# Load, zeroing and store DMAs re-split and re-timed: weight and bias lanes in the distance attention, accumulator clearing, and the shifted-position stores of the relative attention

A Trainium2 kernel in raw Bass, reviewed for correctness before it was run.

## The reference

~~~python
import numpy as np
import jax
import jax.numpy as jnp
def _softmax(x, axis=-1):
    return jax.nn.softmax(x, axis=axis)
def _gelu(x):
    return jax.nn.gelu(x, approximate=True)
def _silu(x):
    return jax.nn.silu(x)
def _sigmoid(x):
    return jax.nn.sigmoid(x)
def _layernorm(x, axis=-1, eps=1e-05):
    m = jnp.mean(x, axis=axis, keepdims=True)
    v = jnp.var(x, axis=axis, keepdims=True)
    return (x - m) / jnp.sqrt(v + eps)
def _scatter_add(tgt, idx, src, axis=0):
    return tgt.at[idx].add(src)
def _segment_sum(src, seg, n):
    return jax.ops.segment_sum(src, seg, n)
kernel_name = 'mk_seq_postln_d2_jaxref_r8_db907c'
def setup_inputs(seed: int=0):
    np.random.seed(seed)
    _w = jnp.asarray
    def _L0_attn_setup():
        import jax, jax.numpy as jnp
        import numpy as np
        HEADS = 16
        DIMS = [64, 64, 64, 64]
        EPS = 0.0001
        P_POW = 2
        def _cdist(Q, K):
            q2 = jnp.sum(Q * Q, axis=-1)
            k2 = jnp.sum(K * K, axis=-1)
            qk = jnp.einsum('hbtd,hbsd->hbts', Q, K)
            d2 = q2[..., :, None] + k2[..., None, :] - 2.0 * qk
            return jnp.sqrt(jnp.maximum(d2, 0.0))
        key = jax.random.key(seed)
        ks = jax.random.split(key, 4)
        b, t, d_in = (2, 256, 128)
        d_proj = HEADS * sum(DIMS)
        X = jax.random.normal(ks[0], (b, t, d_in), dtype=jnp.float32)
        W_in = jax.random.normal(ks[1], (d_in, d_proj), dtype=jnp.float32) * d_in ** (-0.5)
        b_in = jnp.zeros((d_proj,), dtype=jnp.float32)
        W_out = jax.random.normal(ks[2], (HEADS * DIMS[2], d_in), dtype=jnp.float32) * (HEADS * DIMS[2]) ** (-0.5)
        b_out = jnp.zeros((d_in,), dtype=jnp.float32)
        return {'X': X, 'W_in': W_in, 'b_in': b_in, 'W_out': W_out, 'b_out': b_out}
    _L0_attn_in = _L0_attn_setup()
    def _L0_ffn_setup():
        import jax, jax.numpy as jnp
        import numpy as np
        CAP_FACTOR = 1.5
        key = jax.random.key(seed)
        ks = jax.random.split(key, 6)
        E, S, D, M = (48, 4, 128, 128)
        K = D // S
        x = jax.random.normal(ks[0], (4, 512, D), dtype=jnp.float32)
        Wr = jax.random.normal(ks[1], (E, D), dtype=jnp.float32) * 0.02
        W1 = jax.random.normal(ks[2], (E, S, D, M), dtype=jnp.float32) * (1.0 / np.sqrt(D))
        b1 = jnp.zeros((E, S, M), dtype=jnp.float32)
        W2 = jax.random.normal(ks[3], (E, S, M, K), dtype=jnp.float32) * (1.0 / np.sqrt(M))
        b2 = jnp.zeros((E, S, K), dtype=jnp.float32)
        return {'x': x, 'Wr': Wr, 'W1': W1, 'b1': b1, 'W2': W2, 'b2': b2}
    _L0_ffn_in = _L0_ffn_setup()
    def _L1_attn_setup():
        import jax, jax.numpy as jnp
        import numpy as np
        import math
        D = 128
        H = 16
        DH = D // H
        def sinusoidal_pe(length, d):
            pos = jnp.arange(length, dtype=jnp.float32)[:, None]
            div = jnp.exp(jnp.arange(0, d, 2, dtype=jnp.float32) * (-math.log(10000.0) / d))
            ang = pos * div
            return jnp.stack([jnp.sin(ang), jnp.cos(ang)], axis=-1).reshape(length, d)
        def _relative_shift(pos_score):
            B, Hh, S1, S2 = pos_score.shape
            padded = jnp.concatenate([jnp.zeros((B, Hh, S1, 1), pos_score.dtype), pos_score], axis=-1)
            padded = padded.reshape(B, Hh, S2 + 1, S1)
            return padded[:, :, 1:].reshape(B, Hh, S1, S2)
        key = jax.random.key(seed)
        ks = jax.random.split(key, 12)
        s = 0.02
        x = jax.random.normal(ks[0], (2, 256, D), dtype=jnp.float32)
        return {'x': x, 'ln_g': jnp.ones((D,), jnp.float32), 'ln_b': jnp.zeros((D,), jnp.float32), 'Wq': jax.random.normal(ks[1], (D, D), jnp.float32) * s, 'bq': jnp.zeros((D,), jnp.float32), 'Wk': jax.random.normal(ks[2], (D, D), jnp.float32) * s, 'bk': jnp.zeros((D,), jnp.float32), 'Wv': jax.random.normal(ks[3], (D, D), jnp.float32) * s, 'bv': jnp.zeros((D,), jnp.float32), 'Wp': jax.random.normal(ks[4], (D, D), jnp.float32) * s, 'Wo': jax.random.normal(ks[5], (D, D), jnp.float32) * s, 'bo': jnp.zeros((D,), jnp.float32), 'u_bias': jax.random.normal(ks[6], (H, DH), jnp.float32) * 0.05, 'v_bias': jax.random.normal(ks[7], (H, DH), jnp.float32) * 0.05}
    _L1_attn_in = _L1_attn_setup()
    def _L1_ffn_setup():
        import jax, jax.numpy as jnp
        import numpy as np
        B, S, D, E = (4, 512, 128, 8)
        key = jax.random.key(seed)
        ks = jax.random.split(key, 6)
        scale = 1.0 / np.sqrt(D)
        return {'tokens': jax.random.normal(ks[0], (B, S, D), dtype=jnp.float32), 'gate_w': jax.random.normal(ks[1], (D, E), dtype=jnp.float32) * scale, 'w0': jax.random.normal(ks[2], (D, D), dtype=jnp.float32) * scale, 'b0': jax.random.normal(ks[3], (D,), dtype=jnp.float32) * 0.01, 'w1': jax.random.normal(ks[4], (D, D), dtype=jnp.float32) * scale, 'b1': jax.random.normal(ks[5], (D,), dtype=jnp.float32) * 0.01}
    _L1_ffn_in = _L1_ffn_setup()
    _d = {'L0_attn_X': _L0_attn_in['X'], 'L0_attn_W_in': _L0_attn_in['W_in'], 'L0_attn_b_in': _L0_attn_in['b_in'], 'L0_attn_W_out': _L0_attn_in['W_out'], 'L0_attn_b_out': _L0_attn_in['b_out'], 'L0_ffn_Wr': _L0_ffn_in['Wr'], 'L0_ffn_W1': _L0_ffn_in['W1'], 'L0_ffn_b1': _L0_ffn_in['b1'], 'L0_ffn_W2': _L0_ffn_in['W2'], 'L0_ffn_b2': _L0_ffn_in['b2'], 'L1_attn_ln_g': _L1_attn_in['ln_g'], 'L1_attn_ln_b': _L1_attn_in['ln_b'], 'L1_attn_Wq': _L1_attn_in['Wq'], 'L1_attn_bq': _L1_attn_in['bq'], 'L1_attn_Wk': _L1_attn_in['Wk'], 'L1_attn_bk': _L1_attn_in['bk'], 'L1_attn_Wv': _L1_attn_in['Wv'], 'L1_attn_bv': _L1_attn_in['bv'], 'L1_attn_Wp': _L1_attn_in['Wp'], 'L1_attn_Wo': _L1_attn_in['Wo'], 'L1_attn_bo': _L1_attn_in['bo'], 'L1_attn_u_bias': _L1_attn_in['u_bias'], 'L1_attn_v_bias': _L1_attn_in['v_bias'], 'L1_ffn_gate_w': _L1_ffn_in['gate_w'], 'L1_ffn_w0': _L1_ffn_in['w0'], 'L1_ffn_b0': _L1_ffn_in['b0'], 'L1_ffn_w1': _L1_ffn_in['w1'], 'L1_ffn_b1': _L1_ffn_in['b1']}
    _x0 = _d['L0_attn_X']
    _d['L0_attn_X'] = jax.random.normal(jax.random.fold_in(jax.random.key(seed), 1), (8, 512, 128), dtype=_x0.dtype)
    del _x0
    return _d
def reference(L0_attn_X, L0_attn_W_in, L0_attn_b_in, L0_attn_W_out, L0_attn_b_out, L0_ffn_Wr, L0_ffn_W1, L0_ffn_b1, L0_ffn_W2, L0_ffn_b2, L1_attn_ln_g, L1_attn_ln_b, L1_attn_Wq, L1_attn_bq, L1_attn_Wk, L1_attn_bk, L1_attn_Wv, L1_attn_bv, L1_attn_Wp, L1_attn_Wo, L1_attn_bo, L1_attn_u_bias, L1_attn_v_bias, L1_ffn_gate_w, L1_ffn_w0, L1_ffn_b0, L1_ffn_w1, L1_ffn_b1):
    def _L0_attn_ref(X, W_in, b_in, W_out, b_out):
        import jax, jax.numpy as jnp
        import numpy as np
        HEADS = 16
        DIMS = [64, 64, 64, 64]
        EPS = 0.0001
        P_POW = 2
        def _cdist(Q, K):
            q2 = jnp.sum(Q * Q, axis=-1)
            k2 = jnp.sum(K * K, axis=-1)
            qk = jnp.einsum('hbtd,hbsd->hbts', Q, K)
            d2 = q2[..., :, None] + k2[..., None, :] - 2.0 * qk
            return jnp.sqrt(jnp.maximum(d2, 0.0))
        b, t, _ = X.shape
        P = X @ W_in + b_in
        P = P.reshape(b, t, HEADS, sum(DIMS))
        P = jnp.transpose(P, (2, 0, 1, 3))
        splits = np.cumsum(DIMS)[:-1]
        Q, K, V, G = jnp.split(P, splits, axis=-1)
        W = jnp.power(EPS + _cdist(Q, K), -P_POW)
        W = W / (EPS + jnp.sum(W, axis=-1, keepdims=True))
        A = jnp.einsum('hbts,hbse->hbte', W, V)
        H = G * A
        H = jnp.transpose(H, (1, 2, 0, 3)).reshape(b, t, HEADS * DIMS[2])
        return H @ W_out + b_out
    def _L0_ffn_ref(x, Wr, W1, b1, W2, b2):
        import jax, jax.numpy as jnp
        import numpy as np
        CAP_FACTOR = 1.5
        orig_shape = x.shape
        D = x.shape[-1]
        E = Wr.shape[0]
        xf = x.reshape(-1, D)
        T = xf.shape[0]
        cap = int(CAP_FACTOR * T / E)
        logits = xf @ Wr.T
        vals, idx = jax.lax.top_k(logits.T, cap)
        w = jax.nn.softmax(vals, axis=-1)
        xg = xf[idx]
        h = jax.nn.gelu(jnp.einsum('ecd,esdm->ecsm', xg, W1) + b1[:, None], approximate=False)
        y = jnp.einsum('ecsm,esmk->ecsk', h, W2) + b2[:, None]
        y = y.reshape(E, cap, D) * w[..., None]
        out = jnp.zeros_like(xf).at[idx.reshape(-1)].add(y.reshape(-1, D))
        return out.reshape(orig_shape)
    def _L1_attn_ref(x, ln_g, ln_b, Wq, bq, Wk, bk, Wv, bv, Wp, Wo, bo, u_bias, v_bias):
        import jax, jax.numpy as jnp
        import numpy as np
        import math
        D = 128
        H = 16
        DH = D // H
        def sinusoidal_pe(length, d):
            pos = jnp.arange(length, dtype=jnp.float32)[:, None]
            div = jnp.exp(jnp.arange(0, d, 2, dtype=jnp.float32) * (-math.log(10000.0) / d))
            ang = pos * div
            return jnp.stack([jnp.sin(ang), jnp.cos(ang)], axis=-1).reshape(length, d)
        def _relative_shift(pos_score):
            B, Hh, S1, S2 = pos_score.shape
            padded = jnp.concatenate([jnp.zeros((B, Hh, S1, 1), pos_score.dtype), pos_score], axis=-1)
            padded = padded.reshape(B, Hh, S2 + 1, S1)
            return padded[:, :, 1:].reshape(B, Hh, S1, S2)
        B, S, Dm = x.shape
        dh = Dm // H
        scale = dh ** (-0.5)
        pe = sinusoidal_pe(S, Dm)
        mu = jnp.mean(x, axis=-1, keepdims=True)
        var = jnp.var(x, axis=-1, keepdims=True)
        xn = (x - mu) / jnp.sqrt(var + 1e-05) * ln_g + ln_b
        q = (xn @ Wq + bq).reshape(B, S, H, dh)
        k = (xn @ Wk + bk).reshape(B, S, H, dh)
        v = (xn @ Wv + bv).reshape(B, S, H, dh)
        p = (pe @ Wp).reshape(S, H, dh)
        content = jnp.einsum('bihd,bjhd->bhij', q + u_bias, k)
        pos = jnp.einsum('bihd,jhd->bhij', q + v_bias, p)
        pos = _relative_shift(pos)
        attn = jax.nn.softmax((content + pos) * scale, axis=-1)
        head = jnp.einsum('bhij,bjhd->bihd', attn, v).reshape(B, S, Dm)
        return head @ Wo + bo
    def _L1_ffn_ref(tokens, gate_w, w0, b0, w1, b1):
        import jax, jax.numpy as jnp
        import numpy as np
        B, S, D, E = (4, 512, 128, 8)
        b, s, d = tokens.shape
        logits = jnp.einsum('bsd,de->bse', tokens, gate_w)
        weights = jax.nn.softmax(logits, axis=-1)
        topk_w, topk_idx = jax.lax.top_k(weights, 2)
        x = tokens.reshape(b * s, d)
        fw = topk_w.reshape(b * s, 2)
        fidx = topk_idx.reshape(b * s, 2)
        e0 = jax.nn.silu(x @ w0.T + b0)
        e1 = jax.nn.silu(x @ w1.T + b1)
        m0 = (fidx[:, 0:1] == 0).astype(x.dtype)
        m1 = (fidx[:, 1:2] == 1).astype(x.dtype)
        out = e0 * fw[:, 0:1] * m0 + e1 * fw[:, 1:2] * m1
        return out.reshape(b, s, d)
    x = L0_attn_X
    x = _layernorm(x + _L0_attn_ref(x, L0_attn_W_in, L0_attn_b_in, L0_attn_W_out, L0_attn_b_out), axis=-1)
    x = _layernorm(x + _L0_ffn_ref(x, L0_ffn_Wr, L0_ffn_W1, L0_ffn_b1, L0_ffn_W2, L0_ffn_b2), axis=-1)
    x = _layernorm(x + _L1_attn_ref(x, L1_attn_ln_g, L1_attn_ln_b, L1_attn_Wq, L1_attn_bq, L1_attn_Wk, L1_attn_bk, L1_attn_Wv, L1_attn_bv, L1_attn_Wp, L1_attn_Wo, L1_attn_bo, L1_attn_u_bias, L1_attn_v_bias), axis=-1)
    x = _layernorm(x + _L1_ffn_ref(x, L1_ffn_gate_w, L1_ffn_w0, L1_ffn_b0, L1_ffn_w1, L1_ffn_b1), axis=-1)
    return x
_drawn_inputs = setup_inputs
def setup_inputs(seed=0):
    import zlib
    import numpy as np
    out = dict(_drawn_inputs(seed))
    spreads = {'L0_attn_b_in': (0.0, 0.1),
     'L0_attn_b_out': (0.0, 0.1),
     'L0_ffn_b1': (0.0, 2.0),
     'L0_ffn_b2': (0.0, 2.0),
     'L1_attn_ln_g': (1.0, 0.6),
     'L1_attn_ln_b': (0.0, 0.8),
     'L1_attn_bq': (0.0, 0.8),
     'L1_attn_bk': (0.0, 2.0),
     'L1_attn_bv': (0.0, 0.305),
     'L1_attn_bo': (0.0, 0.1)}
    factors = {'L0_ffn_Wr': 6.324,
     'L0_ffn_W1': 6.742,
     'L0_ffn_W2': 5.988,
     'L1_attn_Wq': 8.0,
     'L1_attn_Wk': 8.0,
     'L1_attn_Wv': 5.742,
     'L1_attn_Wp': 8.0,
     'L1_attn_u_bias': 8.0,
     'L1_attn_v_bias': 8.0,
     'L1_ffn_b0': 64.0,
     'L1_ffn_b1': 64.0}
    for name, (base, spread) in spreads.items():
        noise = np.random.default_rng([zlib.crc32(name.encode()), seed]).standard_normal(out[name].shape)
        drawn = base * np.exp(spread * noise) if base else spread * noise
        out[name] = jnp.asarray(drawn.astype(out[name].dtype))
    for name, factor in factors.items():
        out[name] = (out[name] * factor).astype(out[name].dtype)
    return out
~~~

## The kernel before

This version passed the check below.

Parts that the change does not touch are left out, as marked.

~~~python
from collections import deque
from contextlib import ExitStack
import numpy as np
import concourse.bass as bass
from concourse import mybir
ALU = mybir.AluOpType
ACT = mybir.ActivationFunctionType
F32 = mybir.dt.float32
U32 = mybir.dt.uint32
AX_X = mybir.AxisListType.X
P = 128
LN_EPS = 1e-5
POW_EPS = 1e-4
class Line:
    def __init__(self, name, new_sem, in_order=False):
        self.name, self.new_sem, self.in_order, self.last = name, new_sem, in_order, None
        self.queue, self.waited = [], {}
        self.stage("start")
    def stage(self, stage):
        self.sem, self.count = self.new_sem(f"{self.name}_{stage}"), 0
    def wait(self, *tickets):
        for t in tickets:
            if t is None:
                continue
            sem, value = t
            if self.waited.get(sem.name, 0) < value:
                self.waited[sem.name] = value
                self.queue.append(lambda e, s=sem, v=value: e.wait_ge(s, v))
    def do(self, emit, *needs, signal=True):
        self.wait(*needs, self.last if self.in_order else None)
        if not signal:
# ... lines 32 to 34 left out
        sem = self.sem
        self.queue.append(lambda e: emit(e).then_inc(sem, 1))
        self.last = (sem, self.count)
        return self.last
    def dma(self, lane, out, in_, *needs):
        self.wait(*needs)
        lane.total += 16
        self.queue.append(lambda e: e.dma_start(out, in_).then_inc(lane.sem, 16))
        return (lane.sem, lane.total)
    def play(self, engine):
        for step in self.queue:
            step(engine)
class Lane:
    def __init__(self, sem):
        self.sem, self.total = sem, 0
class Machine:
    def __init__(self, nc, ctx):
        self.nc, self.ctx = nc, ctx
        self.pe = Line("pe", self.semaphore)
        self.act = Line("act", self.semaphore)
        self.dve = Line("dve", self.semaphore)
        self.pool = Line("pool", self.semaphore, in_order=True)
        self.sp = Line("sp", self.semaphore)
        self.stage_ctx = None
    def semaphore(self, name):
        return self.ctx.enter_context(self.nc.semaphore(name))
    def lane(self, name):
        return Lane(self.semaphore(name))
    def sb(self, name, shape, dt=F32):
        return self.ctx.enter_context(self.nc.sbuf_tensor(name, shape, dt))
    def stage_sb(self, name, shape, dt=F32):
        return self.stage_ctx.enter_context(self.nc.sbuf_tensor(name, shape, dt))
# ... lines 67 to 69 left out
    def close_stage(self):
        lines = (self.pe, self.act, self.dve, self.pool)
        last = [(line.sem, line.count) for line in lines if line.count]
        for line in lines + (self.sp,):
            line.wait(*[t for t in last if t[0] is not line.sem])
            line.wait(*[t for t in last if t[0] is line.sem])
    def matmul(self, out, lhsT, rhs, *needs, start=True, stop=True, signal=True):
        return self.pe.do(lambda e: e.matmul(out, lhsT, rhs, start=start, stop=stop), *needs, signal=signal)
    def transpose(self, out, in_, ident, *needs, signal=True):
        return self.pe.do(lambda e: e.transpose(out, in_, ident), *needs, signal=signal)
    def activate(self, out, in_, func, *needs, **kw):
        return self.act.do(lambda e: e.activation(out, in_, func, **kw), *needs)
    def load_table(self, name):
        self.act.do(lambda e: e.preload_act_table_set(name), signal=False)
    def scalar_op(self, line, out, in_, s1, s2, op0, op1, *needs):
        if op1 is None:
# ... lines 86 to 113 left out
def inverse_deviation(m, tmp, n, t):
    _, mv, lg, rstd = tmp[0:4]
    t = m.activate(lg[:, 0:n], mv[:, 0:n, 1], ACT.Ln, t, m.k["ready"], bias=m.k["eps"][:, 1:2])
    return m.activate(rstd[:, 0:n], lg[:, 0:n], ACT.Exp, t, scale=-0.5, bias=m.k["eps"][:, 2:3])
def normalise_rows(m, x, out, tmp, n, t, *needs):
    mv, rstd = tmp[1], tmp[3]
# ... lines 120 to 127 left out
def distance_attention(m, d, x1):
    B, T, D = d["X"].shape
    H, E = 16, 64
    G = 4
    NG = H // G
    NT = T // P
    sb = m.stage_sb
    k = m.k
    W = sb("a_W_in", [P, 4, H, E])
    Wo = sb("a_W_out", [P, H // 2, D])
    brow = sb("a_b_rows", [4 * H, E])
    bcol = sb("a_b_cols", [P, H // 2, 4])
    bk2 = sb("a_bk_m2", [P, H // 2])
    bv = sb("a_bv", [P, H, E])
    bo = sb("a_bo", [P, D])
    pick = sb("a_pick", [P, 2, 32])
    X = sb("a_X", [P, 2, NT, D])
    XT = sb("a_XT", [P, T])
    QA = sb("a_QA", [E + 2, 2, G, T])
    KA = sb("a_KA", [E + 2, 2, G, T])
    GT = sb("a_GT", [P, 3, 2, T])
    V = sb("a_V", [P, 2, NT, G, E])
    SQ = sb("a_SQ", [P, 2, 2, T])
    sums_out = sb("a_sums_out", [P, T])
    S = sb("a_S", [P, 2, G, NT, T])
    W2 = sb("a_W2", [P, 2, T])
    WS = sb("a_WS", [P, G, T])
    RR = sb("a_RR", [P, 2, T])
    HT = sb("a_HT", [P, H // 2, T])
    tmp = ln_buffers(sb, "a_ln", NT)
    score_ps, pv_ps, prj_ps = m.ps[0:2], m.ps[2], m.ps[3]
    l_w, l_b, l_x = m.lane("a_l_w"), m.lane("a_l_b"), [m.lane(f"a_l_x{i}") for i in range(2)]
    m.sp.dma(l_x[0], X[:, 0, :, :], d["X"][0].rearrange("(n p) d -> p n d", p=P))
    t_x = [(l_x[0].sem, l_x[0].total), None]
    m.sp.dma(l_b, brow[:, :], d["b_in"].rearrange("(r e) -> r e", e=E))
    m.sp.dma(l_b, bv[:, :, :], d["b_in"].rearrange("(a h c e) -> a h c e", a=1, h=H, c=4)[:, :, 2, :]
             .broadcast_to([P, H, E]))
    m.sp.dma(l_b, bo[:, :], d["b_out"].rearrange("(a e) -> a e", a=1).broadcast_to([P, D]))
    t_b = (l_b.sem, l_b.total)
    for c in range(4):
        m.sp.dma(l_w, W[:, c, :, :], d["W_in"].rearrange("p (h c e) -> p h c e", h=H, c=4)[:, :, c, :])
    m.sp.dma(l_w, Wo[:, :, :], d["W_out"].rearrange("(q p) n -> p q n", p=P))
    t_w = (l_w.sem, l_w.total)
    t = m.memset(m.pool, pick[:, :, :], 0.0)
    m.pool.wait(t)
    for odd in range(2):
        half = slice(E * odd, E * odd + E)
        m.memset(m.pool, pick[half, 0, odd:odd + 1], 1.0)
        m.memset(m.pool, pick[half, 1, odd:odd + 1], 0.25)
    m.memset(m.pool, QA[E:E + 2, :, :, :], 1.0)
    m.memset(m.pool, KA[E:E + 2, :, :, :], 1.0)
    t_const = (m.pool.sem, m.pool.count)
    t = m.transpose(prj_ps[0:E, 0, 0:4 * H], brow[:, :], k["ident"][0:4 * H, 0:4 * H], t_b, k["ready"])
    src = prj_ps[0:E, 0, 0:4 * H].rearrange("p (q o c) -> p o q c", o=2, c=4)
    m.copy(m.dve, bcol[0:E, :, :], src[:, 0], t)
    t = m.copy(m.dve, bcol[E:P, :, :], src[:, 1])
    t_bc = m.scalar_op(m.dve, bk2[:, :], bcol[:, :, 1], -2.0, None, ALU.mult, None, t)
    prj_free = [t_bc, None]
    turn = {"prj": 1, "score": 0}
    score_free = [None, None]
    pv_free = [None, None]
    xT_ready, xT_used = {}, {}
    row_lane, rows_sent, rows_summed = [m.lane("a_l_q2"), m.lane("a_l_k2")], [None, None], [None]
    squared, projected, scored, values_ready = [None, None], {}, {}, {}
    S_used = [None, None]
    unit_ready, d2_done, w_done, pv_done = {}, {}, {}, {}
    gt_used = {}
    ht_used = [None]
# ... lines 196 to 200 left out
        return i, prj_ps[:, i, :], prj_free[i]
    def load_x(b):
        if b < B and b > 0:
            t_x[b % 2] = m.sp.dma(l_x[b % 2], X[:, b % 2, :, :], d["X"][b].rearrange("(n p) d -> p n d", p=P),
                                  x_used.get(b - 2))
    def transpose_x(b):
        i, bank, free = prj_bank()
        for n in range(NT):
            t = m.transpose(bank[:, n * P:(n + 1) * P], X[:, b % 2, n, :], k["ident"][:, :], t_x[b % 2], free,
                            k["ready"], signal=n == NT - 1)
        xT_ready[b] = m.copy(m.dve, XT[:, :], bank, t, xT_used.get(b - 1))
        prj_free[i] = xT_ready[b]
    def project_pair(u, pr, parts=(0, 1, 3)):
        b, g = divmod(u, NG)
        s = u % 2
        q = 2 * g + pr
        for part in parts:
            i, bank, free = prj_bank()
            t = m.matmul(bank, W[:, part, 2 * q:2 * q + 2, :], XT[:, :], t_w, xT_ready[b], free)
            if part == 3:
                gate_ready[u, pr] = m.scalar_op(m.dve, GT[:, u % 3, pr, :], bank, bcol[:, q, 3:4], None, ALU.add, None,
                                                t, t_bc, gt_used.get(u - 3))
                prj_free[i] = gate_ready[u, pr]
                continue
            dst = (QA, KA)[part]
            for odd in range(2):
                rows = slice(E * odd, E * odd + E)
                if part == 0:
                    v = m.scalar_op(m.dve, QA[0:E, s, 2 * pr + odd, :], bank[rows, :], bcol[rows, q, 0:1], None,
                                    ALU.add, None, t, t_bc, scored.get(u - 2))
                else:
                    v = m.scalar_op(m.dve, KA[0:E, s, 2 * pr + odd, :], bank[rows, :], -2.0, bk2[rows, q:q + 1],
                                    ALU.mult, ALU.add, t, t_bc, scored.get(u - 2))
            projected[u] = prj_free[i] = v
            for odd in range(2):
                src = dst[0:E, s, 2 * pr + odd, :]
                squared[part] = m.tensor_op((m.pool, m.dve)[part], SQ[E * odd:E * odd + E, part, pr, :], src, src,
                                            ALU.mult, v, rows_summed[0])
    def square_rows(u):
        s = u % 2
        i, bank, free = prj_bank()
        for part in range(2):
            for pr in range(2):
                at = 32 * (2 * part + pr)
                t = m.matmul(bank[at:at + 32, :], pick[:, part, :], SQ[:, part, pr, :], squared[part], t_const, free)
        rows_summed[0] = t
        t = prj_free[i] = m.copy(m.dve, sums_out[:, :], bank, t, *rows_sent)
        for part, dst in ((0, QA), (1, KA)):
            row = E + part
            for pr in range(2):
                at = 32 * (2 * part + pr)
                rows_sent[part] = m.sp.dma(row_lane[part],
                                           dst[row:row + 1, s, 2 * pr:2 * pr + 2, :].rearrange("a g t -> a (g t)"),
                                           sums_out[at:at + 2, :], t, t_const, scored.get(u - 2))
        unit_ready[u] = (projected[u], *rows_sent)
    def values(u):
        b, g = divmod(u, NG)
        s = u % 2
        for half in range(2):
            i, bank, free = prj_bank()
            for n in range(2):
                t = m.matmul(bank[:, n * G * E:(n + 1) * G * E], XT[:, (2 * half + n) * P:(2 * half + n + 1) * P],
                             W[:, 2, G * g:G * g + G, :], t_w, xT_ready[b], free, signal=n == 1)
            xT_used[b] = t
            src = bank.rearrange("p (n g e) -> p n g e", n=2, g=G)
            bias = bv[:, G * g:G * g + G, :].unsqueeze(1).broadcast_to([P, 2, G, E])
            t = m.tensor_op(m.dve, V[:, s, 2 * half:2 * half + 2, :, :], src, bias, ALU.add, t, t_b, pv_done.get(u - 2))
            prj_free[i] = t
        values_ready[u] = t
    def distances(u, h, between):
        s = u % 2
        for half in range(2):
            i = turn["score"]
            turn["score"] = 1 - i
            ps = score_ps[i]
            for n in range(2):
                sl = 2 * half + n
                t = m.matmul(ps[:, n, :], KA[:, s, h, sl * P:(sl + 1) * P], QA[:, s, h, :], *unit_ready[u],
                             score_free[i], signal=n == 1)
            v = m.scalar_op(m.dve, S[:, s, h, 2 * half:2 * half + 2, :], ps[:, :, :], 0.0, None, ALU.max, None,
                            t, S_used[s])
            score_free[i] = v
            scored[u] = t
            if half == 0 and between:
                between.popleft()()
        flat = S[:, s, h, :, :].rearrange("p n t -> p (n t)")
        d2_done[u, h] = m.activate(flat, flat, ACT.Sqrt, v, bias=k["eps"][:, 2:3])
        if between:
            between.popleft()()
    def weights(u, h):
        s = u % 2
        flat = S[:, s, h, :, :].rearrange("p n t -> p (n t)")
        t = m.activate(flat, flat, ACT.Ln, d2_done[u, h], k["ready"], bias=k["eps"][:, 0:1])
        w_done[u, h] = m.activate(flat, flat, ACT.Exp, t, scale=-2.0, bias=k["eps"][:, 2:3])
    def sum_tiles(u, h):
        s = u % 2
        m.tensor_op(m.pool, W2[:, :, :], S[:, s, h, 0:2, :], S[:, s, h, 2:4, :], ALU.add, w_done[u, h])
        ws_done[u, h] = m.tensor_op(m.pool, WS[:, h, :], W2[:, 0, :], W2[:, 1, :], ALU.add, ws_used[h])
    def apply_pair(u, pr):
        b, g = divmod(u, NG)
        s = u % 2
        values, sums = pv_ps[:, 0, :], pv_ps[:, 1, :]
        rows = [slice(0, E), slice(E, P)]
        heads = (2 * pr, 2 * pr + 1)
        for n in range(NT):
            for odd, h in enumerate(heads):
                t = m.matmul(values[rows[odd], :], V[:, s, n, h, :], S[:, s, h, n, :], w_done[u, h], values_ready[u],
                             pv_free[0], start=n == 0, stop=n == NT - 1, signal=n == NT - 1)
        pv_done[u] = t
        for odd, h in enumerate(heads):
            c = m.matmul(sums[rows[odd], :], k["ones"][:, 0:E], WS[:, h, :], ws_done[u, h], pv_free[1])
            ws_used[h] = c
        S_used[s] = c
        v = m.tensor_op(m.dve, HT[:, 2 * g + pr, :], values, GT[:, u % 3, pr, :], ALU.mult, t, gate_ready[u, pr],
                        ht_used[0])
        gt_used[u] = pv_free[0] = v
        to_divide[u, pr] = (v, c)
    def divide_pair(u, pr):
        v, c = to_divide[u, pr]
        a = m.activate(RR[:, pr, :], pv_ps[:, 1, :], ACT.Ln, c, rr_used[pr], bias=k["eps"][:, 0:1])
        pv_free[1] = a
        inverse[u, pr] = m.activate(RR[:, pr, :], RR[:, pr, :], ACT.Exp, a, scale=-1.0, bias=k["eps"][:, 2:3])
    def normalise_pair(u, pr):
        ht = HT[:, 2 * (u % NG) + pr, :]
        rr_used[pr] = ht_ready[0] = m.tensor_op(m.dve, ht, ht, RR[:, pr, :], ALU.mult, inverse[u, pr],
                                                to_divide[u, pr][0])
    to_divide, gate_ready, inverse = {}, {}, {}
    rr_used, ht_ready, ws_used, ws_done = [None, None], [None], [None] * G, {}
    def finish_batch(b):
        Y = X[:, b % 2]
        for n in range(NT):
            t_xb = m.tensor_op(m.pool, Y[:, n, :], Y[:, n, :], bo[:, :], ALU.add, t_b, t_x[b % 2], xT_ready[b])
        i, bank, free = prj_bank()
        for n in range(NT):
            for q in range(H // 2):
                t = m.matmul(bank[:, n * P:(n + 1) * P], HT[:, q, n * P:(n + 1) * P], Wo[:, q, :], ht_ready[0], free,
                             start=q == 0, stop=q == H // 2 - 1, signal=q == H // 2 - 1 and n == NT - 1)
        ht_used[0] = t
        v = m.tensor_op(m.dve, Y, bank.rearrange("p (n c) -> p n c", n=NT), Y, ALU.add, t, t_xb)
        prj_free[i] = v
        moments[0] = row_moments(m, Y, tmp, NT, v)
    def normalise_batch(b):
        o = x1[:, b * NT:(b + 1) * NT, :]
        r = x_used[b] = normalise_rows(m, X[:, b % 2], o, tmp, NT, inverse_deviation(m, tmp, NT, moments[0]))
        load_x(b + 2)
        rows = slice(b * T, (b + 1) * T)
        m.sp.dma(out_lane[0], m.x1_dram[rows, :].rearrange("(n p) d -> p n d", p=P), o, r)
        m.sp.dma(out_lane[1], m.acc_dram[0][rows, :].rearrange("(n p) d -> p n d", p=P), o, r)
    moments = [None]
    units = B * NG
    load_x(1)
    transpose_x(0)
    project_pair(0, 0)
    project_pair(0, 1)
    square_rows(0)
    values(0)
    for u in range(units + 2):
        now, before, after = u < units, 0 < u <= units, u + 1 < units
        ended = u - 2 if u >= 2 and (u - 2) % NG == NG - 1 else None
        between = deque()
        if after:
            if (u + 1) % NG == 0:
                between.append(lambda: transpose_x((u + 1) // NG))
            for pr in range(2):
                for part in (0, 1, 3):
                    between.append(lambda pr=pr, part=part: project_pair(u + 1, pr, (part,)))
        if u >= 2:
            between.insert(min(1, len(between)), lambda: normalise_pair(u - 2, 1))
        if before:
            for h in range(G):
                sum_tiles(u - 1, h)
        if now:
            for h in range(G):
                distances(u, h, between)
            m.load_table("natural_log_exp_and_others")
        while between:
# ... lines 377 to 396 left out
        if now:
            weights(u, 2)
            weights(u, 3)
    m.x1_stored = [(l.sem, l.total) for l in out_lane]
def route(m, d, x1):
    E, D = d["Wr"].shape
    T = x1.shape[1] * P
    C = int(1.5 * T / E)
    HALF = T // 2
# ... lines 406 to 410 left out
    L = sb("r_L", [P, HALF])
# ... lines 412 to 432 left out
    t_off = m.memset(m.dve, off[64:P, :], float(HALF))
    x1T_ready, free = [], [w, None]
    for q in range(T // 512):
        bank = ps[0][:, q % 2, :]
# ... lines 437 to 476 left out
NACC = 4
def experts(m, d, beside):
    E, NS, D, M = d["W1"].shape
    K = d["W2"].shape[3]
    k, sb = m.k, m.stage_sb
    NB = 8
# ... lines 483 to 506 left out
    def load_weights(e):
        i = e % NB
        m.sp.wait(w_used.get(e - NB))
        m.sp.dma(l_w[i], W1[:, i, :, :], d["W1"][e].rearrange("s d m -> d s m"))
        t_w[e] = m.sp.dma(l_w[i], W2[:, i, :, :], d["W2"][e].rearrange("s m k -> m s k"))
    def gather(e):
        i = e % NB
        m.pool.wait(m.routed, *m.x1_stored, xg_used.get(e - NB))
        lane = l_g[i]
        lane.total += 16
        m.pool.queue.append(lambda g, e=e, i=i, lane=lane: g.indirect_dma_start(
            xg[:, i, :], None, m.x1_dram[:, :], bass.IndirectOffsetOnAxis(m.token[:, e:e + 1], 0)).then_inc(lane.sem, 16))
        t_g[e] = (lane.sem, lane.total)
    evac = {}
# ... lines 521 to 549 left out
    def scatter(e):
# ... lines 551 to 556 left out
        lane = l_s[j]
        m.pool.wait(v, y_sent.get(e - NACC), *m.x1_stored, m.zeroed)
        lane.total += 16
        m.pool.queue.append(lambda g, e=e, j=j, lane=lane: g.indirect_dma_start(
            m.acc_dram[j][:, :], bass.IndirectOffsetOnAxis(m.token[:, e:e + 1], 0), y[:, j, :], None,
            compute_op=ALU.add).then_inc(lane.sem, 16))
        y_sent[e] = (lane.sem, lane.total)
    act_done = {}
# ... lines 565 to 611 left out
def relative_attention(m, d, dffn, out, x1):
    B, T, D, H = 8, 512, 128, 16
    DH = D // H
    NT = T // P
    HB = H // 2
    SCALE = float(DH) ** -0.5
    LEFT = [(0, 0, 3), (1, 3, 2), (2, 5, 1)]
    RIGHT = [(0, 0), (1, 1), (2, 2), (0, 3), (1, 4), (0, 5)]
    ROWS = 6 * DH
# ... lines 621 to 627 left out
    PART = sb("c_PART", [P, 3, 3, T], BF16)
    RES = sb("c_RES", [P, 3, T])
    QU = sb("c_QU", [P, 2, HB, T], BF16)
    QV = sb("c_QV", [P, 2, HB, T], BF16)
    KR = sb("c_KR", [P, 2, HB // 2, T], BF16)
    PR = sb("c_PR", [P, H // 2, T], BF16)
    V = sb("c_V", [P, 2, NT, H, 32])
# ... lines 635 to 689 left out
    def send_parts(n):
        for j, part in enumerate((0, 1, 2, 0, 1, 0) if n == 2 else (0, 0, 0, 1, 1, 2)):
            part_sent[n] = m.sp.dma(stack_lane, stack_rows(n)[j], PART[:, n, part, :], low[n], sent_read[0])
        return part_sent[n]
    def stack_half(n, half, odd):
        v = m.stack_dram[n].rearrange("(q o r) t -> o r q t", o=2, r=ROWS)[odd]
        return v[:, half * (HB // 2):(half + 1) * (HB // 2), :]
    t = m.matmul(j_ps, Wp[:, :], peT[:, :], t_in, st["j"])
    m.memset(m.dve, cols[:, 5:6], 0.0)
    m.act.wait((m.dve.sem, m.dve.count))
    m.dve.wait((m.dve.sem, m.dve.count))
    st["j"] = split_high(j_ps, t, (2, cols[:, 5:6]))
    split_middle(2)
# ... lines 703 to 714 left out
    XN = sb("c_XN", [P, NT, D])
    XNT = sb("c_XNT", [P, T])
    NU, NK = 2, 3
    U = sb("c_U", [P, NU, NT, T + 1])
    SK = sb("c_SK", [P, NK, NT, T])
    TS = x1.rearrange("p (s n r) d -> p s n (r d)", s=2, n=NT)
    MX = sb("c_MX", [P, 2, NT])
    EX = sb("c_EX", [P, 2, NT, T])
    OT = sb("c_OT", [P, T])
    RS = sb("c_RS", [P, NT])
    HD = sb("c_HD", [P, 2, NT, H, DH])
    HDT = sb("c_HDT", [P, T])
    Y = sb("c_Y", [P, NT, D])
# ... lines 728 to 730 left out
    z = m.memset(m.pool, U[:, :, :, 0:1], 0.0)
    l_store = [m.lane(f"c_l_store{i}") for i in range(NU)]
    l_fetch = [m.lane(f"c_l_fetch{i}") for i in range(NK)]
    l_stack = [m.lane(f"c_l_stack{i}") for i in range(2)]
    stored, fetched, sk_used = {}, {}, {}
    ts_ready, ts_used, ex_ready, pv_done, hd_used = {}, {}, {}, {}, [None, None]
    stacks, sent, v_ready, users = {}, {}, {}, {}
    def prepare(b):
# ... lines 739 to 742 left out
        yield
        r = normalise_rows(m, x, XN, tmp, NT, t, st.get("xn"))
        yield
        for n in range(NT):
            t = m.transpose(j_ps[:, n * P:(n + 1) * P], XN[:, n, :], k["ident"][:, :], r, st["j"], signal=n == NT - 1)
        st["xn"] = t
        st["j"] = xt = m.scalar_op(m.dve, XNT[:, :], j_ps, cols[:, 3:4], cols[:, 4:5], ALU.mult, ALU.add, t, cols_ready,
                                   st.get("xnt"))
        yield
        t = m.matmul(j_ps, Wq[:, :], XNT[:, :], xt, st["j"])
# ... lines 753 to 766 left out
        for n in range(NT):
            t = m.matmul(j_ps[:, n * P:(n + 1) * P], XNT[:, n * P:(n + 1) * P], Wv[:, :], st["j"], signal=n == NT - 1)
        st["xnt"] = t
        st["j"] = v_ready[b] = m.tensor_op(
            m.dve, V[:, b % 2, :, :, 0:DH], j_ps.rearrange("p (n h e) -> p n h e", n=NT, h=H),
            bv[:, :].rearrange("p (h e) -> p h e", h=H).unsqueeze(1).broadcast_to([P, NT, H, DH]), ALU.add, t,
            users.get((b - 2, "pv")), z)
        yield
        sent[b] = send_parts(2)
        yield
    def load_stacks(c):
        b, half = divmod(c, 2)
        i = c % 2
        used = [stack_used.get((c - 2, kind)) for kind in ("pos", "content")]
        for odd in range(2):
            rs = slice(64 * odd, 64 * odd + ROWS)
            for tile, n, step in ((QV, 1, 2), (QU, 0, 2), (KR, 2, 1)):
                dst = tile[rs, i, odd:HB:2, :] if step == 2 else tile[rs, i, :, :]
                t = m.sp.dma(l_stack[i], dst, stack_half(n, half, odd), sent[b], z, *used)
        stacks[c] = t
        if half:
            sent_read[0] = t
    def positions(w, n):
        b, h = divmod(w, H)
        c, g = w // HB, h % HB
        i, j2, j = w % NU, w % NK, n % 2
        t = m.matmul(u_ps[j], QV[:, c % 2, g, n * P:(n + 1) * P], PR[:, h // 2, :], stacks[c], pr_loaded, st["u"][j])
        a = st["u"][j] = m.activate(U[:, i, n, 1:T + 1], u_ps[j], ACT.Copy, t, z, stored.get(w - NU))
        if n == NT - 1:
            stack_used[c, "pos"] = t
            stored[w] = m.act.dma(l_store[i], m.shift_dram[j2].rearrange("(n p) c -> p n c", p=P), U[:, i, :, :], a,
                                 fetched.get(w - NK))
    def fetch(w):
        j2 = w % NK
        flat = m.shift_dram[j2].rearrange("a c -> (a c)")[T:T + T * T]
        fetched[w] = m.sp.dma(l_fetch[j2], SK[:, j2, :, :], flat.rearrange("(n p c) -> p n c", p=P, c=T), stored[w],
                              sk_used.get(w - NK))
    def scores(w, n):
        b, h = divmod(w, H)
        c, g = w // HB, h % HB
        i, s, j = w % NK, w % 2, n % 2
        t = m.matmul(c_ps[j], QU[:, c % 2, g, n * P:(n + 1) * P], KR[:, c % 2, g // 2, :], stacks[c], st["c"][j])
        m.dve.wait(t, fetched[w], ts_used.get(w - 2))
        v = st["c"][j] = m.dve.do(lambda e: e.tensor_tensor_reduce(
            TS[:, s, n, :], c_ps[j], SK[:, i, n, :], 1.0, -3.0e38, ALU.add, ALU.max, MX[:, s, n:n + 1]))
        stack_used[c, "content"] = t
        sk_used[w] = v
    def less_max(w):
        s = w % 2
        ts_ready[w] = [m.scalar_op(m.pool if n == NT - 1 else m.dve, TS[:, s, n, :], TS[:, s, n, :], MX[:, s, n:n + 1],
                                   None, ALU.subtract, None, sk_used[w]) for n in range(NT)]
    def turn_exp(w, half):
        s = w % 2
        for c in range(2):
            jb = 2 * half + c
            for n in range(NT):
                t = m.transpose(t_ps[:, c, n * P:(n + 1) * P], TS[:, s, n, jb * P:(jb + 1) * P], k["ident"][:, :],
                                *ts_ready[w], st["t"], signal=n == NT - 1)
        a = m.activate(EX[:, s, 2 * half:2 * half + 2, :], t_ps[:, :, :], ACT.Exp, t, pv_done.get(w - 2),
                       scale=SCALE, bias=k["eps"][:, 2:3])
        st["t"] = a
        ts_used[w] = t
        ex_ready[w] = a
    def apply(w):
        b, h = divmod(w, H)
        for jb in range(NT):
            t = m.matmul(o_ps[32 * jb:32 * jb + 32, :], V[:, b % 2, jb, h, :], EX[:, w % 2, jb, :], ex_ready[w],
                         v_ready[b], st["o"])
        pv_done[w] = users[b, "pv"] = t
        ot_ready[w] = st["o"] = m.copy(m.dve, OT[:, :], o_ps, t, st["ot"])
    def fold_apply(w):
# ... lines 838 to 841 left out
        v = m.dve.do(lambda e: e.reciprocal(RS[:, :], n_view[:, :, DH]), t)
        t = m.tensor_op(m.dve, HD[:, b % 2, :, h, :], n_view[:, :, 0:DH], RS[:, :].unsqueeze(2).broadcast_to([P, NT, DH]),
                        ALU.mult, v, hd_used[b % 2])
        st["j"] = t
# ... lines 846 to 848 left out
    def finish(b, hd_ready):
        x = x2[:, b % 3]
        for n in range(NT):
            xb = m.tensor_op(m.pool, Y[:, n, :], x[:, n, :], bo[:, :], ALU.add, joiner.ready[b], t_in, st.get("y"))
            t = m.transpose(j_ps[:, n * P:(n + 1) * P], HD[:, b % 2, n, :, :].rearrange("p h e -> p (h e)"),
                            k["ident"][:, :], hd_ready, st["j"], signal=n == NT - 1)
        x2_used[b] = xb
        hd_used[b % 2] = t
        st["j"] = v = m.copy(m.dve, HDT[:, :], j_ps, t, st.get("hdt"))
        yield
        for n in range(NT):
            t = m.matmul(j_ps[:, n * P:(n + 1) * P], HDT[:, n * P:(n + 1) * P], Wo[:, :], v, st["j"])
        st["hdt"] = t
        st["j"] = v = m.tensor_op(m.dve, Y[:, :, :], j_ps.rearrange("p (n c) -> p n c", n=NT), Y[:, :, :],
                                  ALU.add, t, xb)
        t = row_moments(m, Y, tmp2, NT, v)
        yield
# ... lines 866 to 877 left out
    W = B * H
    LEAD = 3
# ... lines 880 to 919 left out
class GatedLayers:
    def __init__(self, m, d, out):
        self.m, self.out = m, out
        D, E = d["gate_w"].shape
# ... lines 924 to 954 left out
    def steps(self, b, st, bank, x3_ready):
        m, D, E, NT, k = self.m, self.D, self.E, self.NT, self.m.k
        x3, LG, PRE, Y, coef, red, cmp = self.x3, self.LG, self.PRE, self.Y, self.coef, self.red, self.cmp
        for n in range(NT):
            t = m.transpose(bank[:, n * P:(n + 1) * P], x3[:, n, :], k["ident"][:, :], x3_ready, st["j"],
                            signal=n == NT - 1)
        st["j"] = xt = m.copy(m.dve, self.XT[:, :, :], bank.rearrange("p (n c) -> p n c", n=NT), t, self.xt_used)
        yield
        for n in range(NT):
            ps = bank[:, 0:2 * D + E]
            t = m.matmul(ps, self.XT[:, n, :], self.WT[:, :], xt, self.ready, st["j"])
            m.copy(m.dve, LG[:, n, :], ps[:, 2 * D:2 * D + E], t)
            st["j"] = pre = m.tensor_op(m.dve, PRE[:, n, :], ps[:, 0:2 * D], self.bb[:, :], ALU.add)
            yield
        self.xt_used = t
        def over_experts(col):
            return col.unsqueeze(2).broadcast_to([P, NT, E])
        t = m.dve.do(lambda e: e.tensor_reduce(red[:, :], LG[:, :, :], AX_X, ALU.max), pre)
        lg = m.tensor_op(m.dve, LG[:, :, :], LG[:, :, :], over_experts(red[:, :]), ALU.subtract, t)
        yield
        ex = m.activate(LG[:, :, :], LG[:, :, :], ACT.Exp, lg, bias=k["eps"][:, 2:3])
        yield
        a = m.activate(PRE[:, :, :], PRE[:, :, :], ACT.Silu, pre)
        m.load_table("natural_log_exp_and_others")
        yield
        t = m.dve.do(lambda e: e.tensor_reduce(red[:, :], LG[:, :, :], AX_X, ALU.add), ex)
        t = m.dve.do(lambda e: e.reciprocal(self.inv[:, :], red[:, :]), t)
        t = m.tensor_op(m.dve, LG[:, :, :], LG[:, :, :], over_experts(self.inv[:, :]), ALU.mult, t)
        r = m.dve.do(lambda e: e.tensor_reduce(red[:, :], LG[:, :, 1:E], AX_X, ALU.max), t)
        m.tensor_op(m.dve, cmp[:, :, 2:E], LG[:, :, 2:E], LG[:, :, 1:2].broadcast_to([P, NT, E - 2]), ALU.is_gt)
        t = m.tensor_op(m.dve, cmp[:, :, 1], LG[:, :, 0], LG[:, :, 1], ALU.is_ge)
        u = m.tensor_op(m.dve, self.m0[:, :], LG[:, :, 0], red[:, :], ALU.is_ge, r)
        t = m.dve.do(lambda e: e.tensor_reduce(self.rank[:, :], cmp[:, :, 1:E], AX_X, ALU.add), t)
        m.tensor_op(m.dve, coef[:, 0, :], LG[:, :, 0], self.m0[:, :], ALU.mult, u)
        t = m.scalar_op(m.dve, self.m1[:, :], self.rank[:, :], 1.0, None, ALU.is_equal, None, t)
# ... lines 990 to 994 left out
        for n in range(NT):
            t = m.dve.do(lambda e, n=n: e.scalar_tensor_tensor(Y[:, n, :], PRE[:, n, D:2 * D], coef[:, 1, n:n + 1],
                                                              Y[:, n, :], ALU.mult, ALU.add))
        t = self.x3_used = m.tensor_op(m.dve, Y[:, :, :], Y[:, :, :], x3[:, :, :], ALU.add, t)
        yield
        t = row_moments(m, Y, self.tmp, NT, t)
# ... lines 1001 to 1007 left out
def two_layers_kernel(nc, ins, out):
    B, T, D = ins["L0_attn_X"].shape
    rows = B * T
    NTT = rows // P
    def part(prefix):
        return {n[len(prefix):]: ap for n, ap in ins.items() if n.startswith(prefix)}
    with ExitStack() as ctx:
        m = Machine(nc, ctx)
        m.ps = [ctx.enter_context(nc.psum_tensor(f"ps{i}", [P, 2, 512], F32)) for i in range(4)]
        m.x1_dram = nc.dram_tensor("x1_dram", (rows, D), F32, kind="Internal").ap()
        m.acc_dram = [nc.dram_tensor(f"acc_dram{j}", (rows, D), F32, kind="Internal").ap() for j in range(NACC)]
        m.shift_dram = [nc.dram_tensor(f"shift_dram{j}", (T, T + 1), F32, kind="Internal").ap() for j in range(3)]
        m.stack_dram = [nc.dram_tensor(f"stack_dram{j}", (16 * 48, T), mybir.dt.bfloat16, kind="Internal").ap()
                        for j in range(3)]
        make_constants(m)
        m.token = m.sb("token", [P, 48], U32)
        m.share = m.sb("share", [P, 48])
        x1 = m.sb("x1", [P, NTT, D])
        zeros = m.sb("zeros", [P, D])
        z = m.memset(m.pool, zeros[:, :], 0.0)
        l_zero = m.lane("l_zero")
        for j in range(1, NACC):
            for q in range(NTT // 4):
                m.zeroed = m.sp.dma(l_zero, m.acc_dram[j][q * 4 * P:(q + 1) * 4 * P, :]
                                    .rearrange("(p n) d -> p n d", p=P),
                                    zeros[:, :].unsqueeze(1).broadcast_to([P, 4, D]), z)
        with ExitStack() as m.stage_ctx:
            m.stage("dist")
            distance_attention(m, part("L0_attn_"), x1)
            m.close_stage()
        with ExitStack() as m.stage_ctx:
            m.stage("route")
            relative = relative_attention(m, dict(part("L1_attn_"), peT=ins["peT"]), part("L1_ffn_"), out, x1)
            next(relative)
            layer_ctx = m.stage_ctx
            with ExitStack() as m.stage_ctx:
                experts_run = experts(m, part("L0_ffn_"), lambda: next(relative))
                next(experts_run)
                route(m, part("L0_ffn_"), x1)
                m.stage("experts")
                next(experts_run)
                m.close_stage()
            m.stage_ctx = layer_ctx
            m.stage("rel")
            next(relative, None)
            m.sp.wait(m.final)
        with nc.Block() as block:
            block.sync(lambda e: m.sp.play(e))
            block.gpsimd(lambda e: m.pool.play(e))
            block.scalar(lambda e: m.act.play(e))
            block.vector(lambda e: m.dve.play(e))
            block.tensor(lambda e: m.pe.play(e))
_INS = ["L0_attn_X", "L0_attn_W_in", "L0_attn_b_in", "L0_attn_W_out", "L0_attn_b_out", "L0_ffn_Wr", "L0_ffn_W1",
# ... lines 1061 to 1069 left out
def kernel(**inputs):
# ... lines 1071 to 1074 left out
    for name in _INS:
        a = np.ascontiguousarray(inputs[name])
        arrays[f"in_{name}"] = a
        args[name] = nc.dram_tensor(f"in_{name}", a.shape, mybir.dt.from_np(a.dtype), kind="ExternalInput").ap()
# ... lines 1079 to 1081 left out
    args["peT"] = nc.dram_tensor("in_peT", peT.shape, F32, kind="ExternalInput").ap()
    out = nc.dram_tensor("out", shape, F32, kind="ExternalOutput").ap()
# ... lines 1084 to 1087 left out
~~~

## The change

The first projections should start as soon as their own quarter of `W_in` has landed, so each quarter gets its own lane and the late-needed `bv`, `bo` and `W_out` move to a lane that is waited on only where they are read. Clearing of the three extra scatter accumulators moves out of the start of the SP queue into trips 1 to 3 of the distance-attention loop. The relative attention stores each head's position scores in two halves, after row tiles 1 and 3, so the first half travels while the second is still being copied out of PSUM.

~~~diff
--- before.py
+++ after.py
@@ -155,20 +155,20 @@
     RR = sb("a_RR", [P, 2, T])
     HT = sb("a_HT", [P, H // 2, T])
     tmp = ln_buffers(sb, "a_ln", NT)
     score_ps, pv_ps, prj_ps = m.ps[0:2], m.ps[2], m.ps[3]
-    l_w, l_b, l_x = m.lane("a_l_w"), m.lane("a_l_b"), [m.lane(f"a_l_x{i}") for i in range(2)]
+    l_w, l_b, l_rest, l_x = [m.lane(f"a_l_w{c}") for c in range(4)], m.lane("a_l_b"), m.lane("a_l_rest"), [m.lane(f"a_l_x{i}") for i in range(2)]
     m.sp.dma(l_x[0], X[:, 0, :, :], d["X"][0].rearrange("(n p) d -> p n d", p=P))
     t_x = [(l_x[0].sem, l_x[0].total), None]
     m.sp.dma(l_b, brow[:, :], d["b_in"].rearrange("(r e) -> r e", e=E))
-    m.sp.dma(l_b, bv[:, :, :], d["b_in"].rearrange("(a h c e) -> a h c e", a=1, h=H, c=4)[:, :, 2, :]
+    t_b = (l_b.sem, l_b.total)
+    t_w = {}
+    for c in (0, 1, 3, 2):
+        t_w[c] = m.sp.dma(l_w[c], W[:, c, :, :], d["W_in"].rearrange("p (h c e) -> p h c e", h=H, c=4)[:, :, c, :])
+    m.sp.dma(l_rest, bv[:, :, :], d["b_in"].rearrange("(a h c e) -> a h c e", a=1, h=H, c=4)[:, :, 2, :]
              .broadcast_to([P, H, E]))
-    m.sp.dma(l_b, bo[:, :], d["b_out"].rearrange("(a e) -> a e", a=1).broadcast_to([P, D]))
-    t_b = (l_b.sem, l_b.total)
-    for c in range(4):
-        m.sp.dma(l_w, W[:, c, :, :], d["W_in"].rearrange("p (h c e) -> p h c e", h=H, c=4)[:, :, c, :])
-    m.sp.dma(l_w, Wo[:, :, :], d["W_out"].rearrange("(q p) n -> p q n", p=P))
-    t_w = (l_w.sem, l_w.total)
+    m.sp.dma(l_rest, bo[:, :], d["b_out"].rearrange("(a e) -> a e", a=1).broadcast_to([P, D]))
+    t_rest = m.sp.dma(l_rest, Wo[:, :, :], d["W_out"].rearrange("(q p) n -> p q n", p=P))
     t = m.memset(m.pool, pick[:, :, :], 0.0)
     m.pool.wait(t)
     for odd in range(2):
         half = slice(E * odd, E * odd + E)
@@ -215,9 +215,9 @@
         s = u % 2
         q = 2 * g + pr
         for part in parts:
             i, bank, free = prj_bank()
-            t = m.matmul(bank, W[:, part, 2 * q:2 * q + 2, :], XT[:, :], t_w, xT_ready[b], free)
+            t = m.matmul(bank, W[:, part, 2 * q:2 * q + 2, :], XT[:, :], t_w[part], xT_ready[b], free)
             if part == 3:
                 gate_ready[u, pr] = m.scalar_op(m.dve, GT[:, u % 3, pr, :], bank, bcol[:, q, 3:4], None, ALU.add, None,
                                                 t, t_bc, gt_used.get(u - 3))
                 prj_free[i] = gate_ready[u, pr]
@@ -259,13 +259,13 @@
         for half in range(2):
             i, bank, free = prj_bank()
             for n in range(2):
                 t = m.matmul(bank[:, n * G * E:(n + 1) * G * E], XT[:, (2 * half + n) * P:(2 * half + n + 1) * P],
-                             W[:, 2, G * g:G * g + G, :], t_w, xT_ready[b], free, signal=n == 1)
+                             W[:, 2, G * g:G * g + G, :], t_w[2], xT_ready[b], free, signal=n == 1)
             xT_used[b] = t
             src = bank.rearrange("p (n g e) -> p n g e", n=2, g=G)
             bias = bv[:, G * g:G * g + G, :].unsqueeze(1).broadcast_to([P, 2, G, E])
-            t = m.tensor_op(m.dve, V[:, s, 2 * half:2 * half + 2, :, :], src, bias, ALU.add, t, t_b, pv_done.get(u - 2))
+            t = m.tensor_op(m.dve, V[:, s, 2 * half:2 * half + 2, :, :], src, bias, ALU.add, t, t_rest, pv_done.get(u - 2))
             prj_free[i] = t
         values_ready[u] = t
     def distances(u, h, between):
         s = u % 2
@@ -328,13 +328,13 @@
     rr_used, ht_ready, ws_used, ws_done = [None, None], [None], [None] * G, {}
     def finish_batch(b):
         Y = X[:, b % 2]
         for n in range(NT):
-            t_xb = m.tensor_op(m.pool, Y[:, n, :], Y[:, n, :], bo[:, :], ALU.add, t_b, t_x[b % 2], xT_ready[b])
+            t_xb = m.tensor_op(m.pool, Y[:, n, :], Y[:, n, :], bo[:, :], ALU.add, t_rest, t_x[b % 2], xT_ready[b])
         i, bank, free = prj_bank()
         for n in range(NT):
             for q in range(H // 2):
-                t = m.matmul(bank[:, n * P:(n + 1) * P], HT[:, q, n * P:(n + 1) * P], Wo[:, q, :], ht_ready[0], free,
+                t = m.matmul(bank[:, n * P:(n + 1) * P], HT[:, q, n * P:(n + 1) * P], Wo[:, q, :], t_rest, ht_ready[0], free,
                              start=q == 0, stop=q == H // 2 - 1, signal=q == H // 2 - 1 and n == NT - 1)
         ht_used[0] = t
         v = m.tensor_op(m.dve, Y, bank.rearrange("p (n c) -> p n c", n=NT), Y, ALU.add, t, t_xb)
         prj_free[i] = v
@@ -354,8 +354,10 @@
     project_pair(0, 1)
     square_rows(0)
     values(0)
     for u in range(units + 2):
+        if 0 < u < NACC:
+            m.zero_accumulator(u)
         now, before, after = u < units, 0 < u <= units, u + 1 < units
         ended = u - 2 if u >= 2 and (u - 2) % NG == NG - 1 else None
         between = deque()
         if after:
@@ -793,10 +795,12 @@
         t = m.matmul(u_ps[j], QV[:, c % 2, g, n * P:(n + 1) * P], PR[:, h // 2, :], stacks[c], pr_loaded, st["u"][j])
         a = st["u"][j] = m.activate(U[:, i, n, 1:T + 1], u_ps[j], ACT.Copy, t, z, stored.get(w - NU))
         if n == NT - 1:
             stack_used[c, "pos"] = t
-            stored[w] = m.act.dma(l_store[i], m.shift_dram[j2].rearrange("(n p) c -> p n c", p=P), U[:, i, :, :], a,
-                                 fetched.get(w - NK))
+        if n % 2:
+            two = slice(n - 1, n + 1)
+            stored[w] = m.act.dma(l_store[i], m.shift_dram[j2].rearrange("(n p) c -> p n c", p=P)[:, two, :],
+                                 U[:, i, two, :], a, fetched.get(w - NK))
     def fetch(w):
         j2 = w % NK
         flat = m.shift_dram[j2].rearrange("a c -> (a c)")[T:T + T * T]
         fetched[w] = m.sp.dma(l_fetch[j2], SK[:, j2, :, :], flat.rearrange("(n p c) -> p n c", p=P, c=T), stored[w],
@@ -1025,13 +1029,14 @@
         x1 = m.sb("x1", [P, NTT, D])
         zeros = m.sb("zeros", [P, D])
         z = m.memset(m.pool, zeros[:, :], 0.0)
         l_zero = m.lane("l_zero")
-        for j in range(1, NACC):
+        def zero_accumulator(j):
             for q in range(NTT // 4):
                 m.zeroed = m.sp.dma(l_zero, m.acc_dram[j][q * 4 * P:(q + 1) * 4 * P, :]
                                     .rearrange("(p n) d -> p n d", p=P),
                                     zeros[:, :].unsqueeze(1).broadcast_to([P, 4, D]), z)
+        m.zero_accumulator = zero_accumulator
         with ExitStack() as m.stage_ctx:
             m.stage("dist")
             distance_attention(m, part("L0_attn_"), x1)
             m.close_stage()
~~~

## The check

The check is the build for the chip, then a run in the instruction-level simulator with its race detector on. The run must end, and the outputs must be finite and agree with the reference within bounds. The ways it can end:

A. it passes
B. a data race: two accesses to the same memory (SBUF, PSUM or DRAM) that nothing orders, a PSUM bank conflict among them
C. a semaphore race: a wait that different increments can meet, or an increment or clear that is not ordered with a wait and can change what the wait sees
D. deadlock or hang: instructions wait on each other for ever, whether the build finds the cycle, the simulator stops, or the run times out
E. NaN or inf turns up in an output or on the way
F. wrong values: finite, but they differ from the reference by more than the check allows
G. a read of memory that was never written or still holds another tile's data, or an access out of bounds
H. the build refuses the kernel: no space, an operand or instruction that the hardware rules do not allow, or a check of the builder such as low-precision accumulation
I. the chip stops the program with an error

## The review, before the run

**Store halves (`positions`), the least trusted place.** Each head now issues two ACT DMAs on `l_store[i]`, so the lane grows by 32 per head. `stored[w]` is written at n=1 and overwritten at n=3.

An intermediate ticket would be dangerous. The Trainium skill (DMA: Bandwidth & Descriptors) says that a count short of the full increments does not tell which bytes landed. `fetch(w)` indexes `stored[w]`, which previously existed only after n=3, so `fetch(w)` is already emitted after n=3 and takes the final value. `stored.get(w - NU)` likewise refers to a finished head. The wait for 32(k+1) can be met only by both halves.

- The next pair on the lane is issued only after ACT has waited `stored.get(w - NU)` for its activations. With W = 128 and two lanes, each lane ends at 64 × 32 = 2048. The PE line's own semaphore already passes 2500 in this stage: 4+4+4+4 signals plus 4 for the fold per head, times 128.
- Source: the first half reads `U[:, i, 0:2, :]` after `a` of n=1. ACT counts in order, so n=0 is covered, as the old single wait at n=3 covered n=0 to 2. Later activations write tiles 2 and 3, which are disjoint. The zero column is ordered by `z`, already waited on ACT.
- Destination: rows 0–255, then 256–511 of `shift_dram[j2]`, which are disjoint. Reuse is guarded by `fetched.get(w - NK)`, now read at n=1. A `.get` that returned None would drop this guard.
- `scores` indexes `fetched[w]`, and `fetch(w)` wants `sk_used` of w−3. With `LEAD = 3` and three buffers, `fetch(w-3)` should belong well before `positions(w, 1)`. The driving loop is among the omitted lines, so this point rests on inference.
- Deadlock: the ACT wait comes earlier, but its ticket comes from an operation already emitted. Emission order is therefore still a valid order for all the in-order queues.

**Weights.** `t_w[c]` is 16 on its own lane. `project_pair` reads `W[:, part, ...]` and waits `t_w[part]` for parts 0, 1 and 3. `values` reads quarter 2 and waits `t_w[2]`. All four are assigned by the loop `for c in (0, 1, 3, 2)` before use.

**Biases and output weights.** `t_b` now covers only `brow`, and its remaining visible reader is the PE transpose. `t_rest` is the third DMA on `l_rest`, value 48, so it covers `bv`, `bo` and `Wo`. Each has its wait: the DVE add in `values`, the Pool add in `finish_batch`, and the output matmul, which gained `t_rest`. That last addition is needed because `t_w` no longer includes `Wo`. All these loads are awaited before the stage closes, so SBUF reuse by later stages is ordered.

**Accumulator clearing.** `units` is 8 × 4 = 32, so trips u = 1, 2, 3 all happen and call `zero_accumulator(1..3)`. That is 3 × 8 DMAs and `l_zero` ends at 384, as before. `m.zeroed` is final before `experts` is built, and `scatter` waits it on Pool. `zeros` is allocated in the kernel context, not the stage. `z` is a start-stage Pool ticket that Pool reaches without needing SP's later work, and the closure's `z` is not rebound. `acc_dram[0]`, written by `normalise_batch`, is not touched by the clearing.

SP used to wait `z` before its first load. The visible early loads write fresh stage tensors and need nothing from Pool.

**Build.** Four more semaphores are taken. The visible lanes and stages add up to less than the 256 on the core, of which some are reserved. SBUF and PSUM allocations are unchanged. The `[P, 2, T+1]` access patterns match on both sides. `NACC` is a module global and is found when the function is called.

**Numerics.** No arithmetic changes. The same bytes are stored in two pieces.

Chances: A 92%, B 3%, C 1%, D 1%, E 0.5%, F 1%, G 0.5%, H 0.8%, I 0.2%.

Forecast: A

## The result

The version passed the check.

## Why

The pass rests on three changes, and in each the tickets still cover what their readers need.

**Split stores, the riskiest place.** `positions` issues a DMA at n=1 and at n=3, both on `l_store[i]`, and writes `stored[w]` each time. For the k-th head on a lane, counted from 0, the tickets are 32k+16 and then 32k+32. A reader holding the first would be unsafe: any sixteen increments from the two DMAs could meet it.

No printed reader holds it. `fetch(w)` uses `stored[w]` with plain indexing. Before the change that key was set only after n=3, and that version passed, so `fetch(w)` was emitted after n=3. No printed hunk changes the driving order. The other reader, `stored.get(w - NU)`, runs two heads later and also gets the final ticket. Since ACT waits it before refilling `U[:, i]`, the next pair on the lane cannot start early.

The source ranges hold too. The first store waits `a` of n=1, and ACT's count includes n=0. The activations of n=2 and n=3 write other tiles of `U`. The destination halves are rows 0–255 and 256–511.

The guard `fetched.get(w - NK)` is now evaluated at n=1 as well as at n=3. The old version could still have passed if `fetch(w - 3)` were emitted between those two calls. In the new one the guard would then have been None at n=1, and the first store could have overwritten rows that the fetch still reads. The loop that sets the order is in omitted lines. The code shown does not close this window. The pass, with the race detector on, is the evidence that it is not hit.

**Divided loads.** `W_out` left the lane that the projections wait on. It is now the third DMA on `l_rest`, so `t_rest` is 48 and covers `bv`, `bo` and `Wo`. The output matmul gained it: `Wo[:, q, :], t_rest, ht_ready[0], free`. The DVE add in `values` and the Pool add in `finish_batch` moved from `t_b` to `t_rest`. Had the add in `values` kept `t_b`, which now covers only `brow`, its first call would have read a bias that no printed wait ordered with its load. The Pool add and the output matmul come after DVE work that follows that first add, so they are already ordered behind `t_rest` through it; their own waits state the order directly. Each quarter of `W` has its own lane, awaited as `t_w[part]` or `t_w[2]`. A call left with bare `t_w` would pass a dictionary of four entries to `sem, value = t` and fail while the program is being emitted.

**Accumulator clearing.** `if 0 < u < NACC:` selects trips 1, 2 and 3 of a loop of 34. Each call issues eight DMAs, since `NTT` is 32, so the lane ends at 24 × 16 = 384, as before. `scatter` is emitted in a later stage and waits the final `m.zeroed`. A bound one lower would have left `acc_dram[3]` uncleared. `zeros` lives in the kernel's context, so its bytes are not reused while the DMAs run.

**Not settled.** The run shows no timing: whether the first projections start sooner, or half stores help, is not run. Other uses of the changed tickets in omitted lines are covered only by the pass.

## On a chip

The simulator pass does not show how the several DMAs on one lane finish on a chip; the Trainium skill (DMA: Bandwidth & Descriptors) says that their engines complete independently and that only the full count means the data has landed. The printed waits on the `l_store`, `l_rest` and `l_zero` lanes use a total that includes every DMA that can be in flight there before that total is reached, given that `fetch(w)` is emitted after n=3, so they meet that rule. No chip run or timing is shown.

## The review in hindsight

The forecast was right. The deciding step was the argument on `fetch(w)`: it indexes `stored[w]`, a key that used to appear only after n=3, so the half ticket has no reader. That settles the most dangerous semaphore from printed code plus the earlier pass, without the omitted loop. The counts 32 per head, 48 on `l_rest` and 384 on `l_zero` are also right, and the note on the output matmul found the one printed reader of `Wo`. Its word "needed" is too strong: `ht_ready[0]` is a DVE ticket later than the first add in `values`, which has itself waited `t_rest`.

One real weakness remains. On `fetched.get(w - NK)` the review said that `fetch(w-3)` "should belong well before" `positions(w, 1)`, and marked this as inference. It could have narrowed the doubt: the old version already rested on the same guard at n=3, so the only new exposure is a fetch emitted between the n=1 and n=3 calls. The driver that would close that window is left out above, so the remaining uncertainty is not the review's fault.

## What to carry to other kernels

When one DMA becomes several on the same semaphore, check that every reader's ticket can be met only by the DMAs it counts, because a partial count does not say which bytes landed. When loads are moved between lanes, list every reader of each moved buffer and check that its wait moved too. When a guard is looked up with `.get` at build time and the lookup moves earlier, check that the entry already exists at the new place, since a missing one silently drops the wait.
